# A change to a kernel

A Trainium2 kernel in raw Bass. Each change is traced through the code before it is run; then its result is given, and at the end why.

## The inputs

The reference program's inputs, by name, type and shape:

~~~text
x: float32 [16, 100, 512]
ctx_2048: float32 [16, 361, 512]
mask_BxS2_ik0: int32 [16, 361]
L0_xattn_ln1_w: float32 [512]
L0_xattn_ln1_b: float32 [512]
L0_xattn_ln2_w: float32 [512]
L0_xattn_ln2_b: float32 [512]
L0_xattn_maa_x: float32 [512]
L0_xattn_maa_w: float32 [512]
L0_xattn_maa_k: float32 [512]
L0_xattn_maa_v: float32 [512]
L0_xattn_maa_r: float32 [512]
L0_xattn_maa_g: float32 [512]
L0_xattn_maa_w1: float32 [512, 160]
L0_xattn_maa_w2: float32 [5, 32, 512]
L0_xattn_time_decay: float32 [512]
L0_xattn_decay_w1: float32 [512, 64]
L0_xattn_decay_w2: float32 [64, 512]
L0_xattn_faaaa: float32 [32, 16, 1]
L0_xattn_Wr: float32 [512, 512]
L0_xattn_Wk: float32 [512, 512]
L0_xattn_Wv: float32 [512, 512]
L0_xattn_Wg: float32 [512, 512]
L0_xattn_Wo: float32 [512, 512]
L0_xattn_gn_w: float32 [512]
L0_xattn_gn_b: float32 [512]
L0_xattn_fmaa_k: float32 [512]
L0_xattn_fmaa_r: float32 [512]
L0_xattn_fWk: float32 [512, 512]
L0_xattn_fWr: float32 [512, 512]
L0_xattn_fWv: float32 [512, 512]
L1_xattn_q_w: float32 [512, 512]
L1_xattn_q_b: float32 [512]
L1_xattn_kv_w: float32 [512, 1024]
L1_xattn_kv_b: float32 [1024]
L1_xattn_out_w: float32 [512, 512]
L1_xattn_out_b: float32 [512]
L1_xattn_postnorm_w: float32 [512]
L1_xattn_mlp_w1: float32 [512, 2048]
L1_xattn_mlp_b1: float32 [2048]
L1_xattn_mlp_w2: float32 [2048, 512]
L1_xattn_mlp_b2: float32 [512]
~~~

## The kernel

This version passes the check below. Parts that the changes do not touch are left out, as marked.

~~~python
from contextlib import ExitStack
import numpy as np
import concourse.bass as bass
from concourse import mybir
F32 = mybir.dt.float32
F32R = mybir.dt.float32r
I32 = mybir.dt.int32
ALU = mybir.AluOpType
ACT = mybir.ActivationFunctionType
P = 128
SEQS, LEN, C = 16, 100, 512
CTX = 361
CT = C // P
GROUPS = 4
GB = SEQS // GROUPS
GT = GB * LEN
TOK = SEQS * LEN
RH, RS = 32, 16
HPT = P // RS
# ... lines 20 to 31 left out
QUADS = RS // 4
# ... lines 33 to 39 left out
LN_EPS, RMS_EPS = 1e-5, 1e-6
# ... lines 41 to 56 left out
    def __init__(self, sem, per=1, base=0):
        self.sem, self.per, self.base = sem, per, base
    def at(self, turn, k=None):
        k = self.per if k is None else k
        return self.base + turn * self.per + k
# ... lines 62 to 66 left out
    def at(self, word):
        self.word = word
# ... lines 69 to 104 left out
def rwkv_perceiver(nc, xT, ctxT, mask, edgeT, s0T, vecs, w_mix1, w_mix2, w_dec1, w_dec2, w_kvrg,
                   w_off, w_q, w_kv, w_out, w_mlp1, w_mlp2, heads, heads_sum, heads_back, out):
    with ExitStack() as ctx:
# ... lines 108 to 115 left out
        heads_sum_sb = sb("heads_sum_sb", [P, CT, RH])
        heads_back_sb = sb("heads_back_sb", [RH, CT, P])
        mean_ones = sb("mean_ones", [P, P])
        eps = sb("eps", [P, 2])
        one = sb("one", [P, 1])
        std_at = mem.word
        std = sb("std", [P, GT])
        rstd = sb("rstd", [P, GT])
# ... lines 124 to 158 left out
        xr_s, xk_s, kk_s = (mem.split(n, [P, CT, GT]) for n in ("xr", "xk", "kk"))
# ... lines 160 to 278 left out
        def load_spread(queue, U, h):
# ... lines 280 to 283 left out
            queue.dma_start(values[n].rearrange("p i n -> p (i n)"), spread(src, 0, RS)).then_inc(values_in[n].sem, 16)
# ... lines 285 to 341 left out
        y_std = sig("y_std")
        y_rstd = sig("y_rstd")
# ... lines 344 to 348 left out
        square3, std3, rstd3 = (first.later(GROUPS) for first in (square_ready, std_ready, rstd_ready))
# ... lines 350 to 355 left out
        relu_ready = sig("relu_ready", CT)
        kk_ready = sig("kk_ready", CT)
# ... lines 358 to 363 left out
        readers = {("ymean", ct): (y_centred, ct + 1) for ct in range(CT)} | {"yvar": (y_std, 1)}
        readers |= {("yback", ct): (y_scaled, ct + 1) for ct in range(CT)}
        readers |= {("o", ct): (x2_ready, ct + 1) for ct in range(CT)}
        readers |= {"mean2": (centred3, 1), "var2": (std3, 1)}
        r1 = Results(nc, ctx, "r1_", bank[0:3], readers)
        readers = {(n, ct): (done, ct + 1) for n, done in (("fr", rr_ready), ("fk", relu_ready), ("fv", ff_ready), ("q", q_ready))
# ... lines 370 to 398 left out
        sq_ready, cstd_ready, crstd_ready = (first.later(GROUPS) for first in (square3, std3, rstd3))
# ... lines 400 to 620 left out
        def _(pe):
# ... lines 622 to 764 left out
            def y_var(g):
                ps = r1.claim(pe, g, "yvar")
                for ct in range(CT):
                    pe.wait_ge(y_square.sem, y_square.at(g, ct + 1))
                    last = mm(ps[0:RH, 0:GT], heads_sum_sb[:, ct, :], squares[:, ct, :], start=ct == 0, stop=ct == CT - 1)
                r1.filled(last, "yvar")
            def y_back(g):
                pe.wait_ge(y_rstd.sem, y_rstd.at(g))
                for ct in range(CT):
                    ps = r1.claim(pe, g, ("yback", ct))
                    r1.filled(mm(ps[:, 0:GT], heads_back_sb[:, ct, :], rstd[0:RH, :], start=True, stop=True), ("yback", ct))
# ... lines 776 to 791 left out
            def channel_mixing(g, n):
# ... lines 793 to 815 left out
                if g is not None:
                    pe.wait_ge(kk_lo_set.sem, kk_lo_set.at(g))
                    for ct in range(CT):
                        project(r2, g, ("fv", ct), w_off_s[3], ct, kk_s)
# ... lines 820 to 828 left out
                if g is not None:
# ... lines 830 to 832 left out
                    for ct in (0, 1):
                        project(r2, g, ("q", ct), w_off_s[4], ct, kk_s)
# ... lines 835 to 839 left out
                if g is not None:
                    for ct in (2, 3):
                        project(r2, g, ("q", ct), w_off_s[4], ct, kk_s)
            channel_mixing(None, 0)
            pe.wait_ge(off_lo.sem, off_lo.at(0, 4))
            pe.wait_ge(ctx_kept.sem, CHUNKS * SEQS)
            for g in range(GROUPS - 1):
                channel_mixing(g, g + 1)
            channel_mixing(GROUPS - 1, None)
# ... lines 849 to 1003 left out
        def _(act):
# ... lines 1005 to 1011 left out
            def std_1(g):
                act.wait_ge(var_full.sem, var_full.at(g))
                af(std, bank[6][:, 0:GT], ACT.Sqrt, bias=eps[:, 0:1]).then_inc(std_ready.sem, 1)
            def affine_1(g):
                act.wait_ge(mixed_ready.sem, mixed_ready.at(g, 0))
                af(ext[:, :, :, 0], edge_sb, ACT.Copy).then_inc(ext_ready.sem, 1)
                act.wait_ge(normed.sem, normed.at(g))
                for ct in range(CT):
                    af(ext[:, ct, :, 1:LEN + 1], by_seq(xa[:, ct, :]), ACT.Identity,
                       bias=vcol("ln1_b", ct), scale=vcol("ln1_w", ct)).then_inc(ext_ready.sem, 1)
# ... lines 1022 to 1025 left out
            def projections(g, first, last_group):
# ... lines 1027 to 1030 left out
                for n, t in enumerate((mix_t4_s, mix_t1_s)):
                    act.wait_ge(mix_rank.sem, mix_rank.at(g, n + 1))
                    af(t[0], t[2], ACT.Copy).then_inc(mix_t_hi.sem, 1)
                for n in range(MIX - 1):
                    if first:
                        await_weights(act, "kvrg", n)
                        af(w_kvrg_s[n][0], w_kvrg_s[n][2], ACT.Copy).then_inc(kvrg_hi.sem, 1)
                    act.wait_ge(mixed_ready.sem, mixed_ready.at(g, n + 1))
                    af(mixed_s[n][0], mixed_s[n][2], ACT.Copy).then_inc(mixed_hi.sem, 1)
                act.wait_ge(rec_stored.sem, 80 * g)
                evict(g, "k", k_sb, ACT.Copy, k_ready)
                if not last_group:
                    square_1(g + 1)
                evict(g, "v", v_sb, ACT.Copy, v_ready)
# ... lines 1045 to 1048 left out
                evict(g, "r", r_sb, ACT.Copy, r_ready)
                if not last_group:
                    affine_1(g + 1)
                for ct in range(CT):
                    ps = ra.take(act, g, ("dec2", ct))
                    af(mixed_w[:, ct, :], ps[:, 0:GT], ACT.Exp, bias=vcol("time_decay", ct)).then_inc(dec_exp.sem, 1)
                for ct in range(CT):
                    act.wait_ge(dec_exp.sem, dec_exp.at(g, ct + 1))
                    af(by_seq(w_sb[:, ct, :])[:, :, 1:LEN], by_seq(mixed_w[:, ct, :])[:, :, 0:LEN - 1],
                       ACT.Exp, scale=-1.0).then_inc(w_ready.sem, 1)
# ... lines 1059 to 1063 left out
            for w in (mix2a_s, mix2b_s):
                af(w[0], w[2], ACT.Copy).then_inc(mix2_hi.sem, 1)
# ... lines 1066 to 1070 left out
            for ct in range(CT):
                af(f_ones[:, ct, :], value_ones, ACT.Copy, scale=vcol("faaaa", ct)).then_inc(f_set.sem, 1)
            def start_states(U, h):
                g, u = divmod(U, UNITS)
                ct, q = divmod(u, QUADS)
                if q == 0 and h == 0:
                    act.wait_ge(tile_in[ct].sem, 32 * g + 32)
                if U > 0:
                    act.wait_ge(scanned.sem, scanned.at(U - 1, h + 1))
                af(ps_v.rearrange("p j (b l) -> p j b l", b=GB)[:, 2 * h:2 * h + 2, :, 0], s0_in[ct][:, q, 2 * h:2 * h + 2, :],
                   ACT.Copy).then_inc(start_state.sem, 1)
            def keep_y(T):
                act.wait_ge(summed.sem, QUADS * (T + 1))
                if T > 0:
                    act.wait_ge(y_stored[(T - 1) % 2].sem, 16 * ((T - 1) // 2 + 1))
                af(y_out, bank[4][:, 0:GT], ACT.Copy).then_inc(y_ready.sem, 1)
            def place_keys(T):
                if T > 0:
                    act.wait_ge(outer_ready.sem, outer_ready.at(QUADS * T - 1))
                af(bank[5][:, 0:GT], rec_in[T % CT][:, 0, :], ACT.Copy).then_inc(keys_placed.sem, 1)
            def keep_bonus(T):
                act.wait_ge(bonus_full.sem, T + 1)
                af(bonus, bank[4][:, 0:GT], ACT.Copy).then_inc(bonus_out.sem, 1)
            def split_ctx(s):
                act.wait_ge(h_in[s % 2].sem, 16 * (s // 2) + 16)
                af(ctx_s[s % 2][0][:, :, 0:CTX], ctx_s[s % 2][2][:, :, 0:CTX], ACT.Copy).then_inc(h_hi_set.sem, 1)
            def keep_ctx_keys(s, m):
                if m == 0 and s > 0:
                    act.wait_ge(ck_stored.sem, 16 * CT * s)
                act.wait_ge(ctx_full.sem, ctx_full.at(s, m + 1))
                af(k_out[m], bank[6 + (s * CHUNKS + m) % 2][:, 0:CTXE], ACT.Identity, bias=vcol("k_b", m)).then_inc(ctx_kept.sem, 1)
            def keep_ctx_values(s, n):
                if s > 0:
                    act.wait_ge(cv_stored[n].sem, 16 * s)
                act.wait_ge(ctx_full.sem, ctx_full.at(s, CT + n + 1))
                w = min(KT_W, CTXE - n * KT_W)
                af(v_out[n][0:w, :], bank[6 + (s * CHUNKS + CT + n) % 2][0:w, :], ACT.Copy).then_inc(ctx_kept.sem, 1)
            def high_ctx_w(m):
                await_weights(act, "ctx", 5 + m)
                af(w_ctx[m][0], w_ctx[m][2], ACT.Copy).then_inc(kv_w_hi.sem, 1)
            for U in range(ALL_UNITS + SUM_LAG):
                T, q = divmod(U, QUADS)
                if U < ALL_UNITS:
                    for h in range(HALF):
                        start_states(U, h)
                        if (U + 1) % UNITS == 0 and h == 0 and U + 1 < ALL_UNITS:
                            act.wait_ge(rec_stored.sem, 80 * ((U + 1) // UNITS + 1))
                        if U + 1 < ALL_UNITS:
                            load_spread(act, U + 1, h)
                        slot = q * HALF + h
                        if slot == 0:
                            place_keys(T)
                        if T > 0 and slot < CT:
                            keep_ctx_keys(T - 1, slot)
                        if T > 0 and slot >= 5:
                            keep_ctx_values(T - 1, slot - 5)
                        if slot == 6:
                            keep_bonus(T)
                        if slot == 4:
                            split_ctx(T)
                if q == 2 and T > 0:
                    keep_y(T - 1)
                if U in (2, 3):
                    high_ctx_w(U - 2)
                n, turn = divmod(U - (GROUPS - 1) * UNITS, 3)
                if 0 <= n < 4 and turn == 2:
                    await_weights(act, "off", n)
                    af(w_off_s[n][0], w_off_s[n][2], ACT.Copy).then_inc(off_hi.sem, 1)
            def split_lat(g):
                act.wait_ge(h_in[g % 2].sem, 16 * (SEQS // 2 + g // 2) + 16)
                af(lat_s[g % 2][0], lat_s[g % 2][2], ACT.Copy).then_inc(h_hi_set.sem, 1)
            act.wait_ge(y_ready.sem, CT * GROUPS)
            act.wait_ge(qb_ready.sem, 1)
            def channel_mixing(g, n):
                def square_y(ct):
                    act.wait_ge(y_centred.sem, y_centred.at(n, ct + 1))
                    af(squares[:, ct, :], y_s[2][:, ct, :], ACT.Square).then_inc(y_square.sem, 1)
                if n is not None:
                    for ct in (0, 1, 2):
                        square_y(ct)
                if g is not None:
                    for ct in range(CT):
                        ps = r2.take(act, g, ("fr", ct))
                        af(rr[:, ct, :], ps[:, 0:GT], ACT.Sigmoid).then_inc(rr_ready.sem, 1)
# ... lines 1155 to 1161 stand in the diff
                if g is not None:
                    for ct in range(CT + 1):
                        if ct < CT:
                            ps = r2.take(act, g, ("fk", ct))
                            af(kk_s[2][:, ct, :], ps[:, 0:GT], ACT.Relu).then_inc(relu_ready.sem, 1)
                        if ct == 0 and g == 0:
                            await_weights(act, "off", 4)
                            af(w_off_s[4][0], w_off_s[4][2], ACT.Copy).then_inc(off_hi.sem, 1)
                        if ct > 0:
                            act.wait_ge(kk_ready.sem, kk_ready.at(g, ct))
                            af(kk_s[0][:, ct - 1, :], kk_s[2][:, ct - 1, :], ACT.Copy).then_inc(kk_hi_set.sem, 1)
                if n is None:
                    for m, w in enumerate((w_k, w_v)):
                        await_weights(act, "kv", m)
                        af(w[0], w[2], ACT.Copy).then_inc(kv_w_hi.sem, 1)
                    split_lat(0)
                if n is not None:
                    for ct in range(CT):
                        act.wait_ge(y_gated.sem, y_gated.at(n, ct + 1))
                        af(y_s[0][:, ct, :], y_s[2][:, ct, :], ACT.Copy).then_inc(y_hi_set.sem, 1)
                if g is not None:
                    act.wait_ge(x3_ready.sem, x3_ready.at(g))
                    af(kk_s[0], x3_raw, ACT.Copy).then_inc(x3_hi_set.sem, 1)
                if n is not None:
                    act.wait_ge(centred3.sem, centred3.at(n))
                    af(squares, x_in3, ACT.Square).then_inc(square3.sem, 1)
                if g is None:
                    keep_ctx_values(SEQS - 1, 0)
                if g is not None:
                    act.wait_ge(q_stored.sem, 16 * g)
                    for ct in (0, 1):
                        ps = r2.take(act, g, ("q", ct))
# ... lines 1194 to 1200 stand in the diff
                        af(q_out[:, ct, :], ps[:, 0:GT], ACT.Identity, bias=q_bias[:, ct:ct + 1], scale=-1.0 / AD).then_inc(q_ready.sem, 1)
                if n is not None:
                    act.wait_ge(xk_ready.sem, xk_ready.at(n, 0))
                    af(ext3[:, :, :, 0], edge3, ACT.Copy).then_inc(ext3_ready.sem, 1)
                    for ct in range(CT):
                        act.wait_ge(normed3.sem, normed3.at(n, ct + 1))
                        af(ext3[:, ct, :, 1:LEN + 1], by_seq(x_in3[:, ct, :]), ACT.Identity,
                           bias=vcol("ln2_b", ct), scale=vcol("ln2_w", ct)).then_inc(ext3_ready.sem, 1)
                    if g is None:
                        for i in (1, 2):
                            keep_ctx_values(SEQS - 1, i)
                        act.wait_ge(cv_stored[0].sem, 16 * SEQS)
                    for m, (x_s, ready) in enumerate(((xr_s, xr_ready), (xk_s, xk_ready))):
                        for ct in range(CT):
                            act.wait_ge(ready.sem, ready.at(n, ct + 1))
                            af(x_s[0][:, ct, :], x_s[2][:, ct, :], ACT.Copy).then_inc(xrk_hi.sem, 1)
            channel_mixing(None, 0)
            act.wait_ge(ck_stored.sem, 16 * CT * SEQS)
            for g in range(GROUPS - 1):
                channel_mixing(g, g + 1)
            channel_mixing(GROUPS - 1, None)
            def keep_keys(ps, c):
                act.wait_ge(k_full.sem, c + 1)
                g, m = divmod(c, CT)
                af(k_lat[g % 2][:, m, :], ps[:, 0:GT], ACT.Identity, bias=vcol("k_b", m)).then_inc(keys_set.sem, 1)
            def exponent(M, a):
                act.wait_ge(min_ready.sem, min_ready.at(M, a + 1))
                af(probs[M % 2 * 4 + a][0:LEN, 0:KEYS], masked_s[a][0:LEN, :], ACT.Exp, bias=row_min[0:LEN, M % 2, a:a + 1], scale=-1.0,
                   accum_out=row_sum[0:LEN, M % 2, a:a + 1]).then_inc(p_ready.sem, 1)
            def keep_probs(M, a):
                act.wait_ge(t_full.sem, 4 * M + a + 1)
                af(pT[M % 2 * 4 + a][0:KT_W], bank[4 + a % 2][0:KT_W, 0:KT_N * LEN].rearrange("p (k n) -> p k n", k=KT_N), ACT.Copy).then_inc(pT_act.sem, 1)
            def keep_inv(M):
                act.wait_ge(inv_full.sem, M + 1)
                af(inv_T, bank[6][:, LEN:2 * LEN], ACT.Copy).then_inc(inv_out.sem, 1)
            def norm_c(g):
                act.wait_ge(resid_ready.sem, resid_ready.at(g))
                af(square_c, mid, ACT.Square).then_inc(sq_ready.sem, 1)
            def root_c(g, first):
                ps = bank[7] if first else bank[6]
                act.wait_ge(ms_full.sem, ms_full.at(g))
                af(std, ps[:, 0:GT], ACT.Sqrt, bias=eps[:, 1:2]).then_inc(cstd_ready.sem, 1)
            def high_w(n):
                w = mlp_w[n]
                await_weights(act, "mlp", n)
                af(w[0], w[2], ACT.Copy).then_inc(mlp_w_hi.sem, 1)
            def high_mid(g):
                act.wait_ge(mid_ready.sem, mid_ready.at(g))
                act.wait_ge(hid_full.sem, hid_full.at(g, 0))
                af(mid_hi, mid, ACT.Copy).then_inc(mid_hi_set.sem, 1)
            def high_out_w():
                await_weights(act, "kv", 2)
                af(w_o[0], w_o[2], ACT.Copy).then_inc(wo_hi.sem, 1)
            def high_attn(g):
                act.wait_ge(attn_in.sem, 32 * g + 32)
                for ct in range(CT):
                    af(attn_s[0][:, ct, :], attn_s[2][:, ct, :], ACT.Identity, bias=vcol("v_b", ct)).then_inc(attn_hi.sem, 1)
            def first_group(M):
                if M == 22:
                    high_out_w()
                if M == STEPS - 8:
                    high_attn(0)
                if M == STEPS:
                    high_w(0)
            act.wait_ge(x3_stored.sem, 16 * GROUPS)
            act.wait_ge(q_stored.sem, 16 * GROUPS)
            act.wait_ge(pads_set.sem, pads_set.per)
            for m in range(CT):
                keep_keys(bank[4 + m], m)
                if m == 1:
                    split_lat(1)
            for M in range(STEPS + 2):
                s, m = divmod(M, CT)
                if M > 1:
                    keep_probs(M - 2, 2)
                    keep_probs(M - 2, 3)
                if M > 1:
                    keep_inv(M - 2)
                if M < STEPS:
                    for a in range(4):
                        exponent(M, a)
                    if s == 0 and m == 2:
                        keep_keys(bank[7], CT)
                    c = s + CT + 1
                    if m == 3 and c < CT * GROUPS:
                        keep_keys(bank[7], c)
                    if m == 0 and s % 4 == 3 and s // 4 + 2 < GROUPS:
                        split_lat(s // 4 + 2)
                first_group(M)
            def mlp(g, first, last_group):
                for f in range(FT):
                    if first and f % 2 == 1 and EARLY_W <= f // 2 + 2 < 2 * W_CHUNKS:
                        high_w(f // 2 + 2)
                    act.wait_ge(hid_full.sem, hid_full.at(g, f + 1))
                    act.wait_ge(hid_lo_set.sem, hid_lo_set.at(g, max(f - HID + 1, 0)))
                    af(hid[f % HID], bank[4 + f % 2][:, 0:GT], ACT.Gelu_apprx_tanh, bias=bias1(f)).then_inc(hid_ready.sem, 1)
                    if not last_group and f == 4:
                        high_attn(g + 1)
                    if not last_group and f == 7:
                        norm_c(g + 1)
                    if not last_group and f == 10:
                        root_c(g + 1, False)
                if not last_group:
                    high_mid(g + 1)
            norm_c(0)
            root_c(0, True)
            for n in range(1, EARLY_W):
                high_w(n)
            high_mid(0)
            for p in range(2):
                act.wait_ge(o_stored[p].sem, 8 * SEQS)
            mlp(0, True, False)
            with act.Fori(1, GROUPS - 1) as g:
                mlp(g, False, False)
            mlp(GROUPS - 1, False, True)
        @block.gpsimd
        def _(pool):
            tt = nc.gpsimd.tensor_tensor
            with pool.Fori(0, GROUPS) as g:
                for n in range(MIX):
                    pool.wait_ge(mix_scaled.sem, mix_scaled.at(g, (n + 1) * CT))
                    m = (mixed_s[n][2] if n < MIX - 1 else mixed_w).rearrange("p c (b l) -> p c b l", b=GB)
                    tt(m, m, ext[:, :, :, 1:LEN + 1], ALU.add).then_inc(mixed_ready.sem, 1)
            def bonus_product(T):
                ct = T % CT
                pool.wait_ge(tile_in[ct].sem, 32 * (T // CT) + 32)
                if T > 0:
                    pool.wait_ge(bonus_full.sem, T)
                tt(rk, rec_in[ct][:, 2, :], rec_in[ct][:, 0, :], ALU.mult).then_inc(rk_ready.sem, 1)
            def low_ctx(s):
                pool.wait_ge(h_hi_set.sem, s + 1)
                hi, lo, raw = (x[:, :, 0:CTX] for x in ctx_s[s % 2])
                tt(lo, raw, hi.bitcast(F32), ALU.subtract).then_inc(h_lo_set.sem, 1)
            def low_ctx_w(m):
                pool.wait_ge(kv_w_hi.sem, m + 1)
                tt(w_ctx[m][1], w_ctx[m][2], w_ctx[m][0].bitcast(F32), ALU.subtract).then_inc(kv_w_lo.sem, 1)
            def bonus_values(T):
                pool.wait_ge(bonus_out.sem, bonus_out.at(T))
                tt(bonus, bonus, rec_in[T % CT][:, 1, :], ALU.mult).then_inc(bonus_ready.sem, 1)
            pool.wait_ge(g_ready.sem, g_ready.at(GROUPS - 1))
            for U in range(ALL_UNITS):
                T, q = divmod(U, QUADS)
                if q == 0:
                    if T > 0:
                        bonus_values(T - 1)
                    bonus_product(T)
                if U == 0:
                    pool.wait_ge(rec_stored.sem, 80 * GROUPS)
                    for hi, lo, _ in ctx_s:
                        nc.gpsimd.memset(hi[:, :, CTX:CTXE].bitcast(F32), 0.0).then_inc(h_pads_set.sem, 1)
                        nc.gpsimd.memset(lo[:, :, CTX:CTXE].bitcast(F32), 0.0).then_inc(h_pads_set.sem, 1)
                    nc.gpsimd.memset(v_out[2], 0.0).then_inc(h_pads_set.sem, 1)
                if q == 2:
                    low_ctx(T)
                if U in (3, 4):
                    low_ctx_w(U - 3)
# ... lines 1357 to 1366 stand in the diff
            def place_keys(s):
                pool.wait_ge(keys_set.sem, CT * (s // 4) + CT)
                if s >= 2:
                    pool.wait_ge(s_full.sem, CT * (s - 1))
                nc.gpsimd.tensor_copy(key_sb[s % 2][:, :, CTXP:KEYS], k_lat[s // 4 % 2][:, :, s % 4 * LEN:s % 4 * LEN + LEN]).then_inc(lat_keys.sem, 1)
            low_lat(0)
            pool.wait_ge(x3_stored.sem, 16 * GROUPS)
            pool.wait_ge(q_stored.sem, 16 * GROUPS)
            low_lat(1)
            for s in range(SEQS):
                place_keys(s)
                if s == 7:
                    pool.wait_ge(wo_hi.sem, wo_hi.at(0))
                    tt(w_o[1], w_o[2], w_o[0].bitcast(F32), ALU.subtract).then_inc(wo_lo.sem, 1)
                if s == SEQS - 1:
                    pool.wait_ge(attn_hi.sem, attn_hi.at(0))
                    i = VECS.index("v_b") * CT
                    tt(attn_s[2], attn_s[2], spread(vec[:, i:i + CT], 2, GT), ALU.add).then_inc(attn_biased.sem, 1)
                    pool.wait_ge(attn_biased.sem, attn_biased.at(0))
                    for ct in range(CT):
                        tt(attn_s[1][:, ct, :], attn_s[2][:, ct, :], attn_s[0][:, ct, :].bitcast(F32), ALU.subtract).then_inc(attn_lo.sem, 1)
                if s % 4 == 0 and 0 < s and s // 4 + 1 < GROUPS:
                    low_lat(s // 4 + 1)
            pool.wait_ge(o_done.sem, STEPS)
            with pool.Fori(0, GROUPS) as g:
                for f in range(FT):
                    pool.wait_ge(hid_ready.sem, hid_ready.at(g, f + 1))
                    pool.wait_ge(hid_used.sem, hid_used.at(g, max(f - HID + 1, 0)))
                    tt(hid_hi[f % HID], hid[f % HID], one.broadcast_to([P, GT]), ALU.mult).then_inc(hid_hi_set.sem, 1)
        @block.vector
        def _(dve):
            v = nc.vector
            v.memset(mean_ones[:, :], 1.0 / C).then_inc(consts_set.sem, 1)
            v.memset(eps[:, 0:1], LN_EPS).then_inc(consts_set.sem, 1)
            v.memset(eps[:, 1:2], RMS_EPS).then_inc(consts_set.sem, 1)
            v.memset(one, 1.0).then_inc(consts_set.sem, 1)
            v.memset(rec_out[:, 3], 0.0).then_inc(consts_set.sem, 1)
            def token_shift(dst, src, done):
                v.tensor_tensor(dst.rearrange("p c (b l) -> p c b l", b=GB), src[:, :, :, 0:LEN], src[:, :, :, 1:LEN + 1], ALU.subtract).then_inc(done.sem, 1)
            def mix_in(dst, moved, src, w, done):
                for ct in range(CT):
                    v.scalar_tensor_tensor(by_seq(dst[:, ct, :]), by_seq(moved[:, ct, :]), vcol(w, ct), src[:, ct, :, 1:LEN + 1],
                                           ALU.mult, ALU.add).then_inc(done.sem, 1)
            def centre_1(g):
                dve.wait_ge(mean_full.sem, mean_full.at(g))
                v.tensor_tensor(xa, xa, spread(bank[7][:, 0:GT], 1, CT), ALU.subtract).then_inc(centred_ready.sem, 1)
            def norm_1(g):
                dve.wait_ge(std_ready.sem, std_ready.at(g))
                v.reciprocal(rstd, std).then_inc(rstd_ready.sem, 1)
                dve.wait_ge(rstd_ready.sem, rstd_ready.at(g))
                v.tensor_tensor(xa, xa, spread(rstd, 1, CT), ALU.mult).then_inc(normed.sem, 1)
                dve.wait_ge(ext_ready.sem, ext_ready.at(g))
                token_shift(shift, ext, shift_ready)
                dve.wait_ge(shift_ready.sem, shift_ready.at(g))
                mix_in(scratch, shift, ext, "maa_x", mixx_ready)
            def low_mixed(g, n):
                dve.wait_ge(mixed_hi.sem, mixed_hi.at(g, n + 1))
                v.tensor_tensor(mixed_s[n][1], mixed_s[n][2], mixed_s[n][0].bitcast(F32), ALU.subtract).then_inc(mixed_lo.sem, 1)
            def projections(g, first, last_group):
                for n, t in enumerate((mix_t4_s, mix_t1_s)):
                    dve.wait_ge(mix_t_hi.sem, mix_t_hi.at(g, n + 1))
                    v.tensor_tensor(t[1], t[2], t[0].bitcast(F32), ALU.subtract).then_inc(mix_t_lo.sem, 1)
                for n, j in enumerate(MIX_ORDER):
                    dst = mixed_s[n][2] if n < MIX - 1 else mixed_w
                    if n == MIX - 1:
                        dve.wait_ge(w_ready.sem, w_ready.at(g, 0))
                    for ct in range(CT):
                        ps = ra.take(dve, g, ("mix", j, ct))
                        v.scalar_tensor_tensor(dst[:, ct, :], ps[:, 0:GT], vcol(VECS[5 + j], ct), shift[:, ct, :],
                                               ALU.add, ALU.mult).then_inc(mix_scaled.sem, 1)
                    if first and n < MIX - 1:
                        w = w_kvrg_s[n]
                        dve.wait_ge(kvrg_hi.sem, n + 1)
                        v.tensor_tensor(w[1], w[2], w[0].bitcast(F32), ALU.subtract).then_inc(kvrg_lo.sem, 1)
                    if n >= 2:
                        low_mixed(g, n - 2)
                low_mixed(g, 3)
                if not last_group:
                    centre_1(g + 1)
                    norm_1(g + 1)
            centre_1(0)
            dve.wait_ge(loaded.sem, ALL_LOADED)
            i = VECS.index("q_b") * CT
            v.tensor_scalar(q_bias, vec[:, i:i + CT], -1.0 / AD, None, ALU.mult).then_inc(qb_ready.sem, 1)
            norm_1(0)
            for n, w in enumerate((mix2a_s, mix2b_s)):
                dve.wait_ge(mix2_hi.sem, n + 1)
                v.tensor_tensor(w[1], w[2], w[0].bitcast(F32), ALU.subtract).then_inc(mix2_lo.sem, 1)
            projections(0, True, False)
            with dve.Fori(1, GROUPS - 1) as g:
                projections(g, False, False)
            projections(GROUPS - 1, False, True)
            dve.wait_ge(g_ready.sem, g_ready.at(GROUPS - 1))
            def outer(U, h):
                g, u = divmod(U, UNITS)
                ct, q = divmod(u, QUADS)
                if q == 0 and h == 0:
                    dve.wait_ge(tile_in[ct].sem, 32 * g + 32)
                    dve.wait_ge(keys_placed.sem, keys_placed.at(U // QUADS))
                n = (2 * U + h) % 4
                dve.wait_ge(values_in[n].sem, 16 * (U // 2) + 16)
                product = ps_v.rearrange("p j (b l) -> p j b l", b=GB)[:, 2 * h:2 * h + 2, :, 1:LEN]
                dve.wait_ge(start_state.sem, start_state.at(U, h + 1))
                v.tensor_tensor(product, spread(by_seq(bank[5][:, 0:GT])[:, :, 0:LEN - 1], 1, 2),
                                values[n].rearrange("p j (b l) -> p j b l", b=GB)[:, :, :, 0:LEN - 1], ALU.mult).then_inc(outer_ready.sem, 1)
            def scan(U, h):
                if h == 0 and U >= RING:
                    dve.wait_ge(summed.sem, U - RING + 1)
                dve.wait_ge(outer_ready.sem, outer_ready.at(U, h + 1))
                w = rec_in[U // QUADS % CT][:, 3, :]
                for i in (2 * h, 2 * h + 1):
                    last = v.tensor_tensor_scan(ring[U % RING][:, i, :], w, bank[i][:, 0:GT], 0.0, ALU.mult, ALU.add)
                last.then_inc(scanned.sem, 1)
            for U in range(ALL_UNITS):
                for h in range(HALF):
                    outer(U, h)
                    scan(U, h)
            def low_off(n):
                w = w_off_s[n]
                dve.wait_ge(off_hi.sem, off_hi.at(0, n + 1))
                v.tensor_tensor(w[1], w[2], w[0].bitcast(F32), ALU.subtract).then_inc(off_lo.sem, 1)
            def channel_mixing(g, n):
                if n is not None:
                    for ct in range(CT):
                        ps = r1.take(dve, n, ("ymean", ct))
# ... lines 1492 to 1499 stand in the diff
                    for ct in range(CT):
                        dve.wait_ge(kk_hi_set.sem, kk_hi_set.at(g, ct + 1))
                        v.tensor_tensor(kk_s[1][:, ct, :], kk_s[2][:, ct, :], kk_s[0][:, ct, :].bitcast(F32), ALU.subtract).then_inc(kk_lo_set.sem, 1)
                if n is None:
                    for m, w in enumerate((w_k, w_v)):
                        dve.wait_ge(kv_w_hi.sem, m + 3)
                        v.tensor_tensor(w[1], w[2], w[0].bitcast(F32), ALU.subtract).then_inc(kv_w_lo.sem, 1)
                if n is not None:
                    for ct in range(CT):
                        ps = r1.take(dve, n, ("yback", ct))
                        v.scalar_tensor_tensor(y_s[2][:, ct, :], ps[:, 0:GT], vcol("gn_w", ct), y_s[2][:, ct, :], ALU.mult, ALU.mult).then_inc(y_scaled.sem, 1)
                    dve.wait_ge(x3_in.sem, 48 * n + 48)
                    for ct in range(CT):
                        dve.wait_ge(y_scaled.sem, y_scaled.at(n, ct + 1))
                        v.scalar_tensor_tensor(y_s[2][:, ct, :], y_s[2][:, ct, :], vcol("gn_b", ct), gate[:, ct, :], ALU.add, ALU.mult).then_inc(y_gated.sem, 1)
                    for ct in range(CT):
                        dve.wait_ge(y_hi_set.sem, y_hi_set.at(n, ct + 1))
                        v.tensor_tensor(y_s[1][:, ct, :], y_s[2][:, ct, :], y_s[0][:, ct, :].bitcast(F32), ALU.subtract).then_inc(y_lo_set.sem, 1)
                    if g is None:
                        low_off(2)
                if g == 0:
                    low_off(4)
                if g is not None:
                    for ct in range(CT):
                        ps = r2.take(dve, g, ("fv", ct))
                        dve.wait_ge(rr_ready.sem, rr_ready.at(g, ct + 1))
                        v.tensor_tensor(rr[:, ct, :], ps[:, 0:GT], rr[:, ct, :], ALU.mult).then_inc(ff_ready.sem, 1)
                    dve.wait_ge(x3_stored.sem, 16 * g)
                    for ct in range(CT):
                        dve.wait_ge(ff_ready.sem, ff_ready.at(g, ct + 1))
                        v.tensor_tensor(x3_raw[:, ct, :], x2[:, ct, :], rr[:, ct, :], ALU.add).then_inc(x3_ready.sem, 1)
                    dve.wait_ge(x3_hi_set.sem, x3_hi_set.at(g))
                    v.tensor_tensor(kk_s[1], x3_raw, kk_s[0].bitcast(F32), ALU.subtract).then_inc(x3_lo_set.sem, 1)
                if n is not None:
                    for ct in range(CT):
                        ps = r1.take(dve, n, ("o", ct))
                        v.tensor_tensor(x2[:, ct, :], ps[:, 0:GT], x_in3[:, ct, :], ALU.add).then_inc(x2_ready.sem, 1)
                    dve.wait_ge(x2_ready.sem, x2_ready.at(n))
                    ps = r1.take(dve, n, "mean2")
# ... lines 1539 to 1546 stand in the diff
                    def mix3(x_s, ct, w, done):
                        v.scalar_tensor_tensor(by_seq(x_s[2][:, ct, :]), by_seq(shift3[:, ct, :]), vcol(w, ct), ext3[:, ct, :, 1:LEN + 1],
                                               ALU.mult, ALU.add).then_inc(done.sem, 1)
                    def low3(x_s, m, ct):
                        dve.wait_ge(xrk_hi.sem, xrk_hi.at(n, m * CT + ct + 1))
                        v.tensor_tensor(x_s[1][:, ct, :], x_s[2][:, ct, :], x_s[0][:, ct, :].bitcast(F32), ALU.subtract).then_inc(xrk_lo.sem, 1)
                    if g is None:
                        for p in range(2):
                            dve.wait_ge(y_stored[p].sem, 16 * CT // 2 * GROUPS)
                        dve.wait_ge(ctx_full.sem, CHUNKS * SEQS)
                    for ct in range(CT):
                        dve.wait_ge(ext3_ready.sem, ext3_ready.at(n, ct + 2))
                        v.tensor_tensor(by_seq(shift3[:, ct, :]), ext3[:, ct, :, 0:LEN], ext3[:, ct, :, 1:LEN + 1], ALU.subtract).then_inc(shift3_ready.sem, 1)
                        dve.wait_ge(shift3_ready.sem, shift3_ready.at(n, ct + 1))
                        mix3(xr_s, ct, "fmaa_r", xr_ready)
                    for ct in range(CT):
                        low3(xr_s, 0, ct)
                    for ct in range(CT):
                        mix3(xk_s, ct, "fmaa_k", xk_ready)
                    for ct in range(CT):
                        low3(xk_s, 1, ct)
            channel_mixing(None, 0)
            for g in range(GROUPS - 1):
                channel_mixing(g, g + 1)
            channel_mixing(GROUPS - 1, None)
            dve.wait_ge(x3_stored.sem, 16 * GROUPS)
            dve.wait_ge(q_stored.sem, 16 * GROUPS)
            for p in range(2):
                v.memset(mask_r[p][:, CTX:CTXP], MASKED).then_inc(pads_set.sem, 1)
                v.memset(mask_r[p][:, CTXP:KEYS], 0.0).then_inc(pads_set.sem, 1)
                v.memset(key_sb[p][:, :, CTXE:CTXP], 0.0).then_inc(pads_set.sem, 1)
                v.memset(val_sb[p][96:KT_W, 3, :], 0.0).then_inc(pads_set.sem, 1)
            for n in range(8):
                v.memset(probs[n][:, KEYS:KPAD], 0.0).then_inc(pads_set.sem, 1)
            dve.wait_ge(pads_set.sem, pads_set.per)
            def mask_keys(s):
                p = s % 2
                dve.wait_ge(mask_in[p].sem, 16 * (s // 2) + 16)
                v.tensor_scalar(mask_r[p][:, 0:CTX], mask_i[p], 0.0, MASKED, ALU.is_equal, ALU.mult).then_inc(mask_ready.sem, 1)
            def keep_values(ps, s):
                dve.wait_ge(v_full.sem, s + 1)
                v.tensor_copy(val_sb[s % 2][0:LEN, 3, :], ps[0:LEN, :]).then_inc(v_set.sem, 1)
            def invert(M):
                dve.wait_ge(p_ready.sem, 4 * M + 4)
                v.reciprocal(row_inv[0:LEN, M % 2, :], row_sum[0:LEN, M % 2, :]).then_inc(inv_set.sem, 1)
                dve.wait_ge(inv_set.sem, 2 * M + 1)
                v.tensor_copy(inv_b[0:LEN], spread(row_inv[0:LEN, M % 2, :], 2, AD)).then_inc(inv_set.sem, 1)
            def least(M, a):
                s, m = divmod(M, CT)
                if a == 0 and m == 0:
                    dve.wait_ge(mask_ready.sem, s + 1)
                if M > 0:
                    dve.wait_ge(p_ready.sem, p_ready.at(M - 1, a + 1))
                dve.wait_ge(s_full.sem, M + 1)
                v.tensor_tensor_reduce(masked_s[a][0:LEN, :], bank[a][0:LEN, 0:KEYS], mask_r[s % 2][0:LEN, :], 1.0, MASKED, ALU.add, ALU.min,
                                          accum_out=row_min[0:LEN, M % 2, a:a + 1]).then_inc(min_ready.sem, 1)
            def keep_probs(M, a):
                dve.wait_ge(t_full.sem, 4 * M + a + 1)
                v.tensor_copy(pT[M % 2 * 4 + a][0:KT_W], bank[4 + a % 2][0:KT_W, 0:KT_N * LEN].rearrange("p (k n) -> p k n", k=KT_N)).then_inc(pT_dve.sem, 1)
            def scale_out(M):
                s, m = divmod(M, CT)
                if m == 0 and s >= 2:
                    dve.wait_ge(o_stored[s % 2].sem, 16 * (s // 2))
                dve.wait_ge(pv_full.sem, M + 1)
                dve.wait_ge(inv_out.sem, M + 1)
                v.tensor_tensor(o_T[s % 2][:, m, :], bank[6][:, 0:LEN], inv_T, ALU.mult).then_inc(o_done.sem, 1)
            def low_w(n):
                dve.wait_ge(mlp_w_hi.sem, mlp_w_hi.at(0, n + 1))
                v.tensor_tensor(mlp_w[n][1], mlp_w[n][2], mlp_w[n][0].bitcast(F32), ALU.subtract).then_inc(mlp_w_lo.sem, 1)
            def low_attn(g):
                for ct in range(CT):
                    dve.wait_ge(attn_hi.sem, attn_hi.at(g, ct + 1))
                    v.scalar_tensor_tensor(attn_s[1][:, ct, :], attn_s[2][:, ct, :], vcol("v_b", ct), attn_s[0][:, ct, :].bitcast(F32),
                                           ALU.add, ALU.subtract).then_inc(attn_lo.sem, 1)
            def residual(ps, g, ct):
                dve.wait_ge(attn_in.sem, 32 * g + 32)
                dve.wait_ge(oc_full.sem, oc_full.at(g, ct + 1))
                v.scalar_tensor_tensor(mid[:, ct, :], ps[:, 0:GT], vcol("out_b", ct), mid[:, ct, :], ALU.add, ALU.add).then_inc(resid_ready.sem, 1)
            def fold(g):
                dve.wait_ge(sq_ready.sem, sq_ready.at(g))
                v.tensor_reduce(square_sum, square_c.rearrange("p c n -> p n c"), mybir.AxisListType.X, ALU.add).then_inc(folded.sem, 1)
            def invert_c(g):
                dve.wait_ge(cstd_ready.sem, cstd_ready.at(g))
                v.reciprocal(rstd, std).then_inc(crstd_ready.sem, 1)
            def scale_c(g, cts):
                dve.wait_ge(crstd_ready.sem, crstd_ready.at(g))
                for ct in cts:
                    v.scalar_tensor_tensor(mid[:, ct, :], mid[:, ct, :], vcol("postnorm_w", ct), rstd, ALU.mult, ALU.mult).then_inc(mid_ready.sem, 1)
# ... lines 1635 to 1666 left out
            def mlp(g, first, last_group):
# ... lines 1668 to 1686 left out
                for ct in range(CT):
                    v.scalar_tensor_tensor(res_out[:, ct, :], bank[ct][:, 0:GT], vcol("mlp_b2", ct), res_out[:, ct, :], ALU.add, ALU.add).then_inc(out_ready.sem, 1)
# ... lines 1689 to 1701 left out
def head_constants():
# ... lines 1703 to 1708 left out
    value_rows = ((value_head * RS + value)[:, None] == (head * RS + chan)[None, :]).astype(np.float32)
# ... lines 1710 to 1712 left out
    heads_sum = np.zeros((P, CT, RH), np.float32)
    for ct in range(CT):
# ... lines 1715 to 1717 left out
def kernel(**inputs):
# ... lines 1719 to 1734 left out
    def by_row(x, axis):
        x = np.moveaxis(x, axis, 0)
        x = x.reshape(CT, HPT, RS, -1).transpose(0, 2, 1, 3).reshape(x.shape)
# ... lines 1738 to 1742 left out
    s0 = ctx[:, 2:2 + RS].reshape(GROUPS, GB, CT, HPT, RS, 4, 4).transpose(0, 4, 3, 2, 6, 5, 1).reshape(GROUPS, P, CT, QUADS, 4, GB)
# ... lines 1744 to 1764 left out
~~~

## The check

Each version is built for the chip and then run in the instruction-level simulator with its race detector on. The run must end, and the outputs must be finite and agree with the reference within bounds. A version can fail by a data race, a semaphore race, a deadlock, NaN or inf, wrong values, a read of memory that it has not written, or a refusal by the build. The simulator fills memory that was never written with NaN and refuses most reads of bytes that still belong to an earlier tile.

## Change 1, to the kernel above

~~~diff
--- before.py
+++ after.py
@@ -1155,7 +1155,7 @@
                 if n is not None:
                     square_y(3)
                     ps = r1.take(act, n, "yvar")
-                    af(std[0:RH, :], ps[0:RH, 0:GT], ACT.Sqrt, bias=eps[0:RH, 0:1], scale=1.0 / RS).then_inc(y_std.sem, 1)
+                    af(std[0:RH, :], ps[0:RH, 0:GT], ACT.Copy, scale=1.0 / RS).then_inc(y_std.sem, 1)
                 if g is None:
                     for m in range(CT):
                         keep_ctx_keys(SEQS - 1, m)
@@ -1194,7 +1194,7 @@
                         af(q_out[:, ct, :], ps[:, 0:GT], ACT.Identity, bias=q_bias[:, ct:ct + 1], scale=-1.0 / AD).then_inc(q_ready.sem, 1)
                 if n is not None:
                     ps = r1.take(act, n, "var2")
-                    af(std, ps[:, 0:GT], ACT.Sqrt, bias=eps[:, 0:1]).then_inc(std3.sem, 1)
+                    af(std, ps[:, 0:GT], ACT.Copy).then_inc(std3.sem, 1)
                 if g is not None:
                     for ct in (2, 3):
                         ps = r2.take(act, g, ("q", ct))
@@ -1357,10 +1357,21 @@
                 pool.wait_ge(scanned.sem, scanned.at(U))
                 tt(ring[U % RING], ring[U % RING], spread(rec_in[T % CT][:, 2, :], 1, 4), ALU.mult).then_inc(weighed.sem, 1)
             bonus_values(TILES - 1)
-            for g in range(GROUPS):
-                for ct in range(CT):
-                    pool.wait_ge(relu_ready.sem, relu_ready.at(g, ct + 1))
-                    tt(kk_s[2][:, ct, :], kk_s[2][:, ct, :], kk_s[2][:, ct, :], ALU.mult).then_inc(kk_ready.sem, 1)
+            def channel_mixing(g, n):
+                if n is not None:
+                    pool.wait_ge(y_std.sem, y_std.at(n))
+                    nc.gpsimd.tensor_scalar(rstd[0:RH, :], std[0:RH, :], LN_EPS, -0.5, ALU.add, ALU.pow).then_inc(y_rstd.sem, 1)
+                if g is not None:
+                    for ct in range(CT):
+                        pool.wait_ge(relu_ready.sem, relu_ready.at(g, ct + 1))
+                        tt(kk_s[2][:, ct, :], kk_s[2][:, ct, :], kk_s[2][:, ct, :], ALU.mult).then_inc(kk_ready.sem, 1)
+                if n is not None:
+                    pool.wait_ge(std3.sem, std3.at(n))
+                    nc.gpsimd.tensor_scalar(rstd, std, LN_EPS, -0.5, ALU.add, ALU.pow).then_inc(rstd3.sem, 1)
+            channel_mixing(None, 0)
+            for g in range(GROUPS - 1):
+                channel_mixing(g, g + 1)
+            channel_mixing(GROUPS - 1, None)
             def low_lat(g):
                 pool.wait_ge(h_hi_set.sem, SEQS + g + 1)
                 tt(lat_s[g % 2][1], lat_s[g % 2][2], lat_s[g % 2][0].bitcast(F32), ALU.subtract).then_inc(h_lo_set.sem, 1)
@@ -1492,8 +1503,6 @@
                         v.scalar_tensor_tensor(y_s[2][:, ct, :], ps[:, 0:GT], -1.0 / RS, y_s[2][:, ct, :], ALU.mult, ALU.add).then_inc(y_centred.sem, 1)
                     if g is None:
                         low_off(0)
-                    dve.wait_ge(y_std.sem, y_std.at(n))
-                    v.reciprocal(rstd[0:RH, :], std[0:RH, :]).then_inc(y_rstd.sem, 1)
                     if g is None:
                         low_off(1)
                 if g is not None:
@@ -1539,8 +1548,6 @@
                     v.tensor_tensor(x_in3, x2, spread(ps[:, 0:GT], 1, CT), ALU.subtract).then_inc(centred3.sem, 1)
                     if g is None:
                         low_off(3)
-                    dve.wait_ge(std3.sem, std3.at(n))
-                    v.reciprocal(rstd, std).then_inc(rstd3.sem, 1)
                     dve.wait_ge(rstd3.sem, rstd3.at(n))
                     for ct in range(CT):
                         v.tensor_tensor(x_in3[:, ct, :], x_in3[:, ct, :], rstd, ALU.mult).then_inc(normed3.sem, 1)
~~~

### Trace

1. The hunks, in order.
 - ACT, "yvar": `std[0:RH, :]` receives `ACT.Copy` with scale 1/RS, no Sqrt or bias. Touches an r1 bank, `std`, `y_std`.
 - ACT, "var2": `std` receives a plain `ACT.Copy`. Touches an r1 bank, `std`, `std3`.
 - Pool: the kk loop becomes `channel_mixing(g, n)`, with two added `tensor_scalar` instructions writing `rstd` and incrementing `y_rstd` and `rstd3`.
 - DVE: the wait on `y_std` and the reciprocal into `rstd[0:RH]` are removed.
 - DVE: the wait on `std3` and the reciprocal into `rstd` are removed; the wait on `rstd3` remains.

2. Arithmetic. Before, `std = Sqrt(ps * 1/RS + eps)` followed by a reciprocal gave (ps/16 + LN_EPS)^-0.5. Now ACT stores ps/16 and Pool computes `LN_EPS, -0.5, ALU.add, ALU.pow`, the same expression. `eps[:, 0:1]` was set with `v.memset(eps[:, 0:1], LN_EPS)`, so the constant matches; RMS_EPS belongs to column 1. For var2, no scale stood in the Sqrt and none stands in the Copy. Could the base be negative? The variance comes from `ACT.Square` outputs through summing or averaging matrices, so it is nonnegative, and LN_EPS is added before the power. No NaN comes from here.

3. Operands. Pool reads `std` and writes `rstd`, both `sb(..., [P, GT])`, so SBUF; the Trainium skill's PSUM page bars GpSimd only from PSUM, which ACT still evacuates. Shapes are [32, 400] and [128, 400] on both sides, starting at partition 0. The argument order (out, in, scalar, scalar, op, op) is that of `v.tensor_scalar(mask_r[p][:, 0:CTX], mask_i[p], 0.0, MASKED, ALU.is_equal, ALU.mult)`. `ACT.Copy` with a scale has the form of the `f_ones` line. The Trainium skill does not say whether Pool accepts pow in `tensor_scalar`; no printed line refuses it, and this remains the residual doubt.

4. Trips of Pool. Calls are (None,0), (0,1), (1,2), (2,3), (3,None). Thus `y_rstd` and `rstd3` occur for n = 0..3 and kk for g = 0..3, once each. The `y_rstd` values are 1, 2, 3, 4, and PE waits with `y_rstd.at(g)` in `y_back`. `kk_ready` still has CT increments per g. The counts agree with the former code.

5. Can Pool's new order close a cycle? In call (0,1) Pool waits `y_std.at(1)` before kk(0). ACT in the same call does `square_y(0..2)`, the fr evictions, `square_y(3)` and the yvar Copy, then the fk loop that waits `kk_ready`. So `y_std` comes before the first `relu_ready` of that call in ACT's program too. The yvar inputs are `y_square` from ACT, fed by DVE's `y_centred(1)`, which DVE issues before its `kk_hi_set` waits. Nothing there needs kk(0).
 After kk(0), Pool waits `std3.at(1)`. ACT reaches it after the fk loop, `y_gated(1)`, `x3_ready(0)`, `centred3(1)` and q(0,1). These need `y_rstd(1)` and kk(0), both already given by Pool. The next Pool wait, `y_std.at(2)`, follows `rstd3(1)`, which DVE needs before `normed3(1)`; that lets ACT finish the call. PE's exact interleaving is partly left out, but the new Pool gates precede no service that those gates require.

6. First and last calls. Call (None,0) comes after `bonus_values(TILES - 1)`, Pool's last recurrence work, so `y_ready` and the context work are not held behind it. In the last call n is None: Pool does kk(3), then `low_lat(0)`, which waits `h_hi_set` at SEQS + 1. ACT's `split_lat(0)` stands after its own fk loop in that call, so kk(3) first is the right order. `rstd3(3)` was given in call (2,3).

7. `std` overwritten while Pool reads it? Within n: Pool's `y_rstd` increment completes the read, PE `y_back` waits it, DVE takes "yback", `y_scaled` leads to `y_gated`, and ACT executes `act.wait_ge(y_gated.sem, y_gated.at(n, ct + 1))` before the var2 Copy. From n to n+1: Pool's `rstd3` increment is waited by DVE, whose multiplies increment `normed3`; ACT waits `normed3.at(n, ct + 1)` for every ct before its next call's yvar Copy. For n = 0, the earlier reader is DVE's `norm_1` reciprocal; `rstd_ready`, then `normed`, then `affine_1(3)` on ACT order it. Closed by those waits.

8. `rstd` now has a writer on another engine, Pool. Pool's write of `rstd[0:RH]` for n+1 follows `y_std(n+1)`, issued by ACT after it waited all four `normed3(n)` increments; the DVE readers of `rstd` have finished. Pool's full write for n follows `std3(n)`, behind `y_gated(n)`, which follows all four "yback" matmuls that read `rstd[0:RH]`. The last `norm_1` read is ordered by `normed` at group 3, waited by ACT. Later, `invert_c` writes `rstd` on DVE, which waited `rstd3.at(3)`. Overlays at `std_at` lie in left-out lines and are not judged.

9. Pool's two writes of `rstd`. The GPSIMD page of the Trainium skill warns that consecutive Pool instructions do not synchronise the cores. Both instructions are partition-wise, each core uses its own 16 partitions, and semaphore chains from step 8 also separate them. No cross-core read exists.

10. Does a removed DVE wait leave something uncovered? Without `y_std`, DVE goes on to `kk_s[1]`, still gated by `kk_hi_set`; ACT reached that after evicting all earlier q results, so PE is done with old `kk_s`. DVE rewrites `y_s[2]` only after "yback", downstream of yvar, so the squares were read. Without `std3`, DVE scales `x_in3` only after `rstd3`, which Pool raises after `std3`; the Square's read of `x_in3` fed var2, so it is complete.

11. Semaphore sharing. `rstd3` is `rstd_ready.later(GROUPS)`, and `crstd_ready` lies four further. DVE increments 1..4, now Pool 5..8, then DVE 9..12. Could Pool's fifth mix with DVE's fourth? DVE's fourth was waited by DVE before `normed(3)`, and ACT's `std3` follows that. DVE's ninth comes after its wait for 8. Between, each Pool increment is separated by `normed3` and ACT. All increments are totally ordered. `std3` and `y_std` keep ACT as their only incrementer. The r1 release through `("yvar": y_std)` and `("var2": std3)` still signals the ACT read of the bank.

12. Weighing. No printed line gives a race, a cycle or a numerical change. The riskiest access is Pool's write of `rstd` against DVE's multiplies of the previous group, closed by ACT's `act.wait_ge(normed3.sem, normed3.at(n, ct + 1))` before the next `y_std`. Pool's unconfirmed pow and the left-out overlays keep some doubt. The forecast is a pass.

Verdict before the run: it passes the check (chance of passing: 85 in 100).

### Result

The version was refused by the build.

~~~text
AssertionError: tensor_scalar on nc.gpsimd: op0=add and op1=pow must each be one of bypass, add, subtract, mult, max, min, is_equal, is_gt, is_ge, is_le, is_lt, the Pool engine's TENSOR_SCALAR op set (neuron-cc: NCC_IXCG966 "Instruction engine check failed (Pool)"; a bit-vector op pair is a Vector-engine-only form there, NCC_IBIR766). not_equal and the bit-vector ops run on nc.vector.tensor_scalar; divide, pow, mod and abs_max on neither engine's tensor_scalar
  line 1768, in kernel: rwkv_perceiver(nc, **args, out=out)
  line 1316, in rwkv_perceiver: @block.gpsimd
  line 1371, in _: channel_mixing(None, 0)
  line 1363, in channel_mixing: nc.gpsimd.tensor_scalar(rstd[0:RH, :], std[0:RH, :], LN_EPS, -0.5, ALU.add, ALU.pow).then_inc(y_rstd.sem, 1)
~~~

## Trying a fix

The message refuses `nc.gpsimd.tensor_scalar` at line 1363, reached from `channel_mixing(None, 0)`: `op0=add` is in the listed Pool set, but `op1=pow` is not. Step 3 left this as a doubt. The change's added line for `rstd[0:RH, :]` sets it off, and its later line `nc.gpsimd.tensor_scalar(rstd, std, LN_EPS, -0.5, ALU.add, ALU.pow)` has the same slip. Moving both to the Vector engine would not help, since the message excludes pow from either engine's `tensor_scalar`. A repair that keeps to what the change does must supply (variance + LN_EPS)^-0.5 without ACT's Sqrt or DVE's reciprocal. ACT can form exp(-0.5 * ln(x)), with 1/RS and `eps` inside Ln. ACT already holds the operands in order, so both instructions go there, with a wait between them.

~~~diff
--- before.py
+++ after.py
@@ -1156,5 +1156,7 @@
                     square_y(3)
                     ps = r1.take(act, n, "yvar")
-                    af(std[0:RH, :], ps[0:RH, 0:GT], ACT.Copy, scale=1.0 / RS).then_inc(y_std.sem, 1)
+                    af(std[0:RH, :], ps[0:RH, 0:GT], ACT.Ln, bias=eps[0:RH, 0:1], scale=1.0 / RS).then_inc(y_std.sem, 1)
+                    act.wait_ge(y_std.sem, y_std.at(n))
+                    af(rstd[0:RH, :], std[0:RH, :], ACT.Exp, scale=-0.5).then_inc(y_rstd.sem, 1)
                 if g is None:
                     for m in range(CT):
@@ -1195,5 +1197,7 @@
                 if n is not None:
                     ps = r1.take(act, n, "var2")
-                    af(std, ps[:, 0:GT], ACT.Copy).then_inc(std3.sem, 1)
+                    af(std, ps[:, 0:GT], ACT.Ln, bias=eps[:, 0:1]).then_inc(std3.sem, 1)
+                    act.wait_ge(std3.sem, std3.at(n))
+                    af(rstd, std, ACT.Exp, scale=-0.5).then_inc(rstd3.sem, 1)
                 if g is not None:
                     for ct in (2, 3):
@@ -1358,19 +1362,8 @@
                 tt(ring[U % RING], ring[U % RING], spread(rec_in[T % CT][:, 2, :], 1, 4), ALU.mult).then_inc(weighed.sem, 1)
             bonus_values(TILES - 1)
-            def channel_mixing(g, n):
-                if n is not None:
-                    pool.wait_ge(y_std.sem, y_std.at(n))
-                    nc.gpsimd.tensor_scalar(rstd[0:RH, :], std[0:RH, :], LN_EPS, -0.5, ALU.add, ALU.pow).then_inc(y_rstd.sem, 1)
-                if g is not None:
-                    for ct in range(CT):
-                        pool.wait_ge(relu_ready.sem, relu_ready.at(g, ct + 1))
-                        tt(kk_s[2][:, ct, :], kk_s[2][:, ct, :], kk_s[2][:, ct, :], ALU.mult).then_inc(kk_ready.sem, 1)
-                if n is not None:
-                    pool.wait_ge(std3.sem, std3.at(n))
-                    nc.gpsimd.tensor_scalar(rstd, std, LN_EPS, -0.5, ALU.add, ALU.pow).then_inc(rstd3.sem, 1)
-            channel_mixing(None, 0)
-            for g in range(GROUPS - 1):
-                channel_mixing(g, g + 1)
-            channel_mixing(GROUPS - 1, None)
+            for g in range(GROUPS):
+                for ct in range(CT):
+                    pool.wait_ge(relu_ready.sem, relu_ready.at(g, ct + 1))
+                    tt(kk_s[2][:, ct, :], kk_s[2][:, ct, :], kk_s[2][:, ct, :], ALU.mult).then_inc(kk_ready.sem, 1)
             def low_lat(g):
                 pool.wait_ge(h_hi_set.sem, SEQS + g + 1)
~~~

No pow remains, and exp(-0.5 ln x) equals the intended power. `y_rstd` and `rstd3` still rise once per group. The new ACT waits depend only on the preceding Ln, so they add no cycle. `y_gated` orders the second use of `std` and `rstd`, and `normed3` orders the next group's. The remaining risks are Ln and Exp rounding against the bounds, and a left-out line that constrains the functions or the incrementer. A pass is likely. Chance of passing: 88 in 100.

The patched version passed the check.

The run confirms that the version builds and that the outputs stay within the bounds; it was not run on a chip. The patch cures the fault for the check: both pow instructions are gone, and the inverse root is still formed without `ACT.Sqrt` or DVE's reciprocal. It gives up the move to Pool, since ACT now also does the second half. The two replacements were not tested apart.

## Why change 1 failed

The deciding rule comes from the message: on Pool both ops of a `tensor_scalar` have to be in a fixed set, whatever the operands and waits are. Before the change no power was asked of any engine on these lines: ACT took `ACT.Sqrt` with `eps` as bias, DVE's `reciprocal` inverted it, and Pool's part here was only the `ALU.mult` of the kk loop.

On a chip. The build refuses this version, so no program exists and nothing reaches a chip.

The trace in hindsight. Step 3 went wrong. It checked memory, shapes and argument order, then wrote of pow on Pool that "no printed line refuses it, and this remains the residual doubt". Absence of a refusal was taken as near-permission, and step 12 carried the doubt into a forecast of a pass. The evidence cited for form was `ALU.is_equal, ALU.mult`, a call on the Vector engine with two other ops, which shows nothing about pow on Pool.

What the printed code did show is that the Pool `tt` calls use `ALU.add`, `ALU.mult` or `ALU.subtract`, and that the printed inverse roots were built from an `ACT.Sqrt` and a Vector `reciprocal`, not from a power. The new op thus had no printed precedent and was the riskiest item of the change. That alone does not prove the refusal, whose list is known here from the message. Step 12 instead named the ordering of `rstd` as the riskiest access. The ordering steps concern a program that was never built, so no run tested them as written; in the patched version ACT writes `rstd` in Pool's place.

To carry over. When a change moves arithmetic to Pool's `tensor_scalar`, check each ALU op against that instruction's op set on that engine: `pow`, `divide`, `mod` and `abs_max` are refused there and on the Vector engine's `tensor_scalar` alike.
